# A change to a kernel

A Trainium2 kernel in raw Bass. Each change is traced through the code before it is run; then its result is given, and at the end why.

## The inputs

From the reference program:

~~~python
kernel_name = 'mk_dlrm_tower_d1_rec_r8_01dc1e'
~~~

The reference program's inputs, by name, type and shape:

~~~text
dense_ctx: float32 [1024, 16]
ids: int32 [1024, 32]
tbl_0: float32 [125000, 16]
tbl_1: float32 [1250, 16]
tbl_2: float32 [1000, 16]
tbl_3: float32 [125000, 16]
tbl_4: float32 [125000, 16]
tbl_5: float32 [1250, 16]
tbl_6: float32 [12500, 16]
tbl_7: float32 [1250, 16]
tbl_8: float32 [1000, 16]
tbl_9: float32 [1000, 16]
tbl_10: float32 [1250, 16]
tbl_11: float32 [125000, 16]
tbl_12: float32 [1250, 16]
tbl_13: float32 [12500, 16]
tbl_14: float32 [1250, 16]
tbl_15: float32 [1250, 16]
tbl_16: float32 [1000, 16]
tbl_17: float32 [1000, 16]
tbl_18: float32 [12500, 16]
tbl_19: float32 [125000, 16]
tbl_20: float32 [125000, 16]
tbl_21: float32 [1250, 16]
tbl_22: float32 [125000, 16]
tbl_23: float32 [125000, 16]
tbl_24: float32 [12500, 16]
tbl_25: float32 [125000, 16]
tbl_26: float32 [125000, 16]
tbl_27: float32 [125000, 16]
tbl_28: float32 [12500, 16]
tbl_29: float32 [125000, 16]
tbl_30: float32 [12500, 16]
tbl_31: float32 [1000, 16]
W_top1: float32 [272, 512]
b_top1: float32 [512]
W_top2: float32 [512, 256]
b_top2: float32 [256]
W_top3: float32 [256, 1]
L0_rec_W0: float32 [128, 1024]
L0_rec_b0: float32 [128]
L0_rec_W1: float32 [128, 2048]
L0_rec_b1: float32 [128]
L0_rec_W2: float32 [128, 2048]
L0_rec_b2: float32 [128]
~~~

## The kernel

This version passes the check below. Parts that the changes do not touch are left out, as marked.

~~~python
from contextlib import ExitStack
import concourse.bass as bass
from concourse import mybir
ALU = mybir.AluOpType
AXIS = mybir.AxisListType
ACT = mybir.ActivationFunctionType
F32 = mybir.dt.float32
F32R = mybir.dt.float32r
I32 = mybir.dt.int32
U32 = mybir.dt.uint32
P = 128
FIELDS = 32
EMBED = 16
HALF = 64
QUAD = 4
COLS = QUAD * P
TILES_PER_BLOCK = EMBED // QUAD
ITEM = 2
GROUP = 4
CHUNKS = FIELDS * HALF // P
GROUPS = CHUNKS // GROUP
ITEMS = CHUNKS // ITEM
XROWS = FIELDS + FIELDS // 2
DENSE = 16
COPY = 32
RUN = 8
WRAP = FIELDS - 2
BYTES = 4
TOP1, TOP2 = 512, 256
def number(t):
    return TILES_PER_BLOCK * t[0] + t[1]
def after(t, n):
    return (t[0], t[1] + n)
def uses_of_parity(t):
    return TILES_PER_BLOCK // 2 * t[0] + t[1] // 2 + 1
TAIL = (0, -1)
SLOT = [(1, 0), (1, 1), (2, 0), (1, 2), (2, 1), (1, 3), (0, 0), (2, 2), TAIL, (1, 4), (0, 1),
        (2, 3), (1, 5), (2, 4), (1, 6), (2, 5), (1, 7), (2, 6), (2, 7)]
EARLY = {-1: [TAIL, (0, 0), (0, 1)],
         0: [(1, 0), (1, 1), (1, 2), (1, 3), (1, 4), (0, 0), TAIL, (1, 5), (0, 1), (1, 6), (1, 7)]}
START = 2
WHOLE, BY_POOL, BY_DVE = range(3)
SPLIT = (BY_POOL, BY_DVE)
RING = (4, 4, 2)
WHOLE2 = (2, 6)
LAST_BY_DVE = [(2, 2), (2, 5), (2, 7)]
ADD_KEPT_AFTER = (1, 1)
KEPT = 4
FOLD_KEPT_AFTER = (2, 2)
LOOKUPS_AFTER = ((0, 0, 2, 0, 1, 2, 3), (0, 0, 1, 1, 1, 2, 2))
LOOKUPS_FIRST = (0, 1)
def kind_of(item, last):
    if item[0] < 2 or item == WHOLE2:
        return WHOLE
    return BY_DVE if last and item in LAST_BY_DVE else BY_POOL
FIRST_UNITS = {(2, 1): (1, 0, 0), (2, 3): (1, 0, 1), (2, 5): (1, 0, 2), (2, 7): (1, 0, 3)}
UNITS = [(1, 0, 0), (1, 0, 1), (1, 0, 2), (1, 0, 3), (2, 0, 0), (1, 1, 0), (1, 1, 1), (1, 1, 2), (1, 1, 3),
         (2, 0, 1), (2, 1, 0), (3, 0, 0), (2, 1, 1), (3, 1, 0)]
def units_to(unit, layers=(1, 2, 3)):
    return len([u for u in UNITS[:UNITS.index(unit) + 1] if u[0] in layers])
def slot_items(n, tiles):
    tile = {0: n + 1, 1: n, 2: n - 1}
    return [x for x in EARLY.get(n, SLOT) if 0 <= tile[x[0]] < tiles]
def of_kind(items, kind, last=False):
    return [x for x in items if x != TAIL and kind_of(x, last) == kind]
class Plan:
    def __init__(self, tiles):
        self.tiles = tiles
        self.steady = [len(of_kind(SLOT, kind)) for kind in (WHOLE, *SPLIT)]
        assert all(TILES_PER_BLOCK * n % ring == 0 for n, ring in zip(self.steady, RING))
    def items(self, s):
        return slot_items(number(s), self.tiles) if isinstance(s[0], int) else SLOT
    def is_last(self, s):
        return isinstance(s[0], int) and number(s) == self.tiles
    def kind(self, s, item):
        return kind_of(item, self.is_last(s))
    def before(self, kind, n):
        return sum(len(of_kind(slot_items(m, self.tiles), kind)) for m in range(-1, n))
    def rank(self, s, item):
        return of_kind(self.items(s), self.kind(s, item), self.is_last(s)).index(item)
    def entry(self, s, item):
        kind = self.kind(s, item)
        if isinstance(s[0], int):
            return self.before(kind, number(s)) + self.rank(s, item)
        return TILES_PER_BLOCK * self.steady[kind] * s[0] + self.before(kind, s[1]) + self.rank(s, item)
    def place(self, s, item, ring):
        kind = self.kind(s, item)
        if isinstance(s[0], int):
            return self.entry(s, item) % ring[kind]
        return (self.before(kind, s[1]) + self.rank(s, item)) % ring[kind]
def dlrm_tower(nc, dense_ctx, ids, tables, w_top1, b_top1, w_top2, b_top2, w_top3,
               w0, b0, w1, b1, w2, b2, xcols, out):
    batch = ids.shape[0]
    BLOCKS = batch // P
    TILES = BLOCKS * TILES_PER_BLOCK
    assert len(tables) == FIELDS
    plan = Plan(TILES)
    LAST0, LAST1, LAST2 = (0, GROUP // ITEM - 1), (1, ITEMS - 1), (2, ITEMS - 1)
    with ExitStack() as ctx:
        def sb(name, shape, dt=F32):
            return ctx.enter_context(nc.sbuf_tensor(name, shape, dt))
        def sb_at(name, shape, dt=F32):
            size = BYTES
            for n in shape[1:]:
                size *= n
            tensor = sb(name, shape, dt)
            return tensor, nc.sbuf_base - size
        def over(name, shape, dt, address):
            return nc.alloc_sbuf_tensor_at(name, shape, dt, offset=address)
        def ps(name, shape):
            return ctx.enter_context(nc.psum_tensor(name, shape, F32))
        def sem(name):
            return ctx.enter_context(nc.semaphore(name))
        w0T = sb("w0T", [P, GROUP, P])
        w0T_tail = sb("w0T_tail", [P, P], F32R)
        w1T = sb("w1T", [P, CHUNKS, P])
        w2T_high = sb("w2T_high", [P, CHUNKS, P], F32R)
        w2T_low = sb("w2T_low", [P, CHUNKS, P], F32R)
        w2T_whole = sb("w2T_whole", [P, ITEM, P])
        wt3 = sb("wt3", [P, TOP2 // P])
        dense_parts = sb("dense_parts", [P, batch], F32R)
        wt_dense_parts = sb("wt_dense_parts", [P, TOP1], F32R)
        ident = sb("ident", [P, P])
        bias0 = sb("bias0", [P, 1])
        bias1 = sb("bias1", [P, 1])
        bias_kept = sb("bias_kept", [P, 1])
        bias_last = sb("bias_last", [P, 1])
        neg_last = sb("neg_last", [P, 1])
        last_tiles = sb("last_tiles", [P, 1])
        bt1 = sb("bt1", [P, TOP1 // P])
        bt2 = sb("bt2", [P, TOP2 // P])
        ids_sb = sb("ids_sb", [P, BLOCKS, FIELDS], I32)
        ids_now = sb("ids_now", [P, FIELDS], I32)
        emb, emb_at = sb_at("emb", [P, FIELDS, EMBED])
# ... lines 135 to 139 left out
        spread, spread_at = zip(*[sb_at(f"spread{p}", [P, CHUNKS, COLS]) for p in range(2)])
# ... lines 141 to 144 left out
        high = [None] + [[sb(f"high{kind}{r}", [P, ITEM, COLS], F32R) for r in range(RING[kind])]
                         for kind in SPLIT]
        unsplit, low = [None], [None]
        for kind in SPLIT:
# ... lines 149 to 162 left out
        WT = [P, 2 * TOP1]
        wt1 = over("wt1", WT, F32, shifted_at)
        wt1_low = over("wt1_low", WT, F32R, shifted_at)
        wt1_high = over("wt1_high", WT, F32R, shifted_at + 2 * TOP1 * BYTES)
        wt2 = over("wt2", WT, F32, emb_at)
        wt2_low = over("wt2_low", WT, F32R, emb_at)
        wt2_high = over("wt2_high", WT, F32R, four_times_at)
        hidden1 = over("hidden1", [P, 2 * TOP1 // P, TOP1], F32, spread_at[0])
        hidden1_low = over("hidden1_low", [P, 2 * TOP1 // P, TOP1], F32R, spread_at[0])
        hidden1_high = over("hidden1_high", [P, 2 * TOP1 // P, TOP1], F32R, spread_at[0] + 2 * TOP1 // P * TOP1 * BYTES)
        y0 = ps("y0", [P, COLS])
        y1 = ps("y1", [P, COLS])
        y2 = [ps(f"y2_{p}", [P, COLS]) for p in range(2)]
        h0 = [ps(f"h0_{p}", [P, COLS]) for p in range(2)]
        h1 = ps("h1", [P, COLS])
        xT = ps("xT", [P, COLS])
        prep = [bank[:, :].rearrange("p (a b) -> p a b", b=P) for bank in y2]
        s_ids = sem("s_ids")
        s_w0 = sem("s_w0")
        s_w1 = sem("s_w1")
        s_w2 = sem("s_w2")
        s_ordered = sem("s_ordered")
        s_dense = sem("s_dense")
        s_biases = sem("s_biases")
        s_wt1 = sem("s_wt1")
        s_wt2 = sem("s_wt2")
# ... lines 189 to 208 left out
        s_xrows = sem("s_xrows")
        s_xcols = sem("s_xcols")
        s_unwrapped = sem("s_unwrapped")
        s_rotated = sem("s_rotated")
        s_first = sem("s_first")
        s_first_rows = sem("s_first_rows")
        s_shifted = sem("s_shifted")
        s_shifted_tail = sem("s_shifted_tail")
        s_spread = [[sem(f"s_spread{p}{g}") for g in range(GROUPS)] for p in range(2)]
        s_made = [sem(f"s_made{kind}") for kind in (WHOLE, *SPLIT)]
        s_high = [None] + [sem(f"s_high{kind}") for kind in SPLIT]
        s_low = [None] + [sem(f"s_low{kind}") for kind in SPLIT]
        s_used = [sem(f"s_used{kind}") for kind in (WHOLE, *SPLIT)]
        s_tail = sem("s_tail")
        s_tail_high = sem("s_tail_high")
        s_tail_low = sem("s_tail_low")
        s_tail_used = sem("s_tail_used")
        s_h0 = sem("s_h0")
        s_h1 = sem("s_h1")
        s_kept0 = sem("s_kept0")
        s_kept1 = sem("s_kept1")
        s_sum_kept = sem("s_sum_kept")
        s_sum2 = sem("s_sum2")
        s_z = sem("s_z")
        s_top_high = sem("s_top_high")
# ... lines 234 to 238 left out
        s_out = sem("s_out")
        flat = lambda ap: ap.rearrange("p a b -> p (a b)")
        w1_raw = flat(spread[0][:, 0:6, :])
        w2_raw = flat(spread[0][:, 6:12, :])
        w0_raw = flat(spread[0][:, 12:14, :])
        w0_wide = flat(spread[1][:, 9:13, :])
        w0_dist = flat(spread[0][:, 14:16, :])
        w_turned = [flat(prod[r][:, :, :]) for r in range(4)]
        dense_wide = flat(spread[1][:, 0:2, :]).rearrange("p (n c) -> p n c", c=P)
        wt_dense = spread[1][:, 2, :]
        unwrapped = flat(spread[1][:, 3:4, :])[:, 0:QUAD * XROWS]
        rotated = [spread[1][:, 4 + c, :] for c in range(GROUP + 1)]
        first_shifted = [y1, y2[0], y2[1], h1, h0[1]]
        FIRST_ORDER = [GROUP, 0, 1, 2, 3]
        y_rows = [acc_kept, acc_last]
        unit_bank = {(1, 0, 0): y0, (1, 0, 1): y1, (1, 0, 2): h0[0], (1, 0, 3): h0[1],
                     (1, 1, 0): y1, (1, 1, 1): h0[0], (1, 1, 2): h0[1], (1, 1, 3): h1,
                     (2, 0, 0): xT, (2, 0, 1): y0, (2, 1, 0): xT, (2, 1, 1): y0,
                     (3, 0, 0): y2[0], (3, 1, 0): y2[1]}
        PREP_GROUPS = 2 + 2 * GROUPS
        block = ctx.enter_context(nc.Block())
        @block.sync
        def _(sp):
            sp.dma_start(ids_sb[:, :, :], ids.rearrange("(n p) f -> p n f", p=P)).then_inc(s_ids, 16)
            sp.dma_start(w0_raw, w0[:, :]).then_inc(s_w0, 16)
            ALL, MORE = FIELDS * HALF, (CHUNKS + WRAP - FIELDS) * HALF
            for to, of in ((slice(0, ALL), slice(0, ALL)), (slice(ALL, ALL + MORE), slice(0, MORE))):
                sp.dma_start(w1_raw[0:HALF, to], w1[HALF:P, of]).then_inc(s_w1, 16)
                sp.dma_start(w1_raw[HALF:P, to], w1[0:HALF, of]).then_inc(s_w1, 16)
            for to, of in ((slice(0, ALL), slice(0, ALL)), (slice(ALL, ALL + MORE), slice(0, MORE))):
                sp.dma_start(w2_raw[:, to], w2[:, of]).then_inc(s_w2, 16)
            for to, of in ((bias0[HALF:P, :], b0[HALF:P]), (bias1[0:HALF, :], b1[HALF:P]),
                           (bias_kept[0:HALF, :], b0[0:HALF]), (bias_kept[HALF:P, :], b1[0:HALF]),
                           (bias_last[:, :], b2)):
                sp.dma_start(to, of.rearrange("(p a) -> p a", a=1)).then_inc(s_biases, 16)
            def load_shifted(t):
                sp.wait_ge(s_xrows, number(t) + 1)
# ... lines 276 to 288 left out
            def load_spread(t, g):
                x = xcols[number(t)]
                k = t[1]
                if not (isinstance(t[0], int) and number(t) < 2):
                    item = (2, GROUP // ITEM * (g + 1) - 1)
                    sp.wait_ge(s_made[plan.kind(after(t, -1), item)], plan.entry(after(t, -1), item) + 1)
                sp.dma_start(spread[k % 2][:, GROUP * g:GROUP * (g + 1), :],
                             bass.AP(x.tensor, x.offset + GROUP * g * COLS,
                                     [[2 * COLS, P // RUN], [0, RUN], [1, GROUP * COLS]])
                             ).then_inc(s_spread[k % 2][g], 16)
            def load_factors(t):
                load_shifted(t)
                if not isinstance(t[0], int) or number(t) >= 1:
                    load_spread(after(t, -1), GROUPS - 1)
                for g in range(GROUPS - 1):
                    load_spread(t, g)
# ... lines 305 to 322 left out
            load_spread((BLOCKS - 1, START + 1), GROUPS - 1)
            sp.wait_ge(s_made[WHOLE], plan.entry((BLOCKS - 1, TILES_PER_BLOCK - 2), LAST0) + 1)
            sp.dma_start(wt1[:, :].rearrange("p (c n) -> p c n", n=TOP1),
                         w_top1[0:2 * P, :].rearrange("(c p) n -> p c n", p=P)).then_inc(s_wt1, 16)
# ... lines 327 to 335 left out
        def _(pool):
# ... lines 337 to 342 left out
            def next_ids(b):
                pool.tensor_copy(ids_now[:, :], ids_sb[:, bass.ds(b, 1), :]).then_inc(s_now, 1)
                pool.wait_ge(s_now, b + 1)
                pool.sem_inc(s_block, 1)
            def begin(b):
                pool.wait_ge(s_looked, 16 * FIELDS * b)
                pool.wait_ge(s_emb, b)
                next_ids(b)
            def look_up(f):
                pool.indirect_dma_start(
                    out=looked_up[:, f, :], out_offset=None, in_=tables[f][:, :],
                    in_offset=bass.IndirectOffsetOnAxis(ap=ids_now[:, f:f + 1].bitcast(U32), axis=0),
                ).then_inc(s_looked, 16)
            def split_low(s, item):
                e, kind = plan.entry(s, item), BY_POOL
                pool.wait_ge(s_high[kind], e + 1)
                r = plan.place(s, item, RING)
                pool.tensor_tensor(low[kind][r][:, :, :], unsplit[kind][r][:, :, :],
                                   high[kind][r][:, :, :].bitcast(F32), ALU.subtract).then_inc(s_low[kind], 1)
            def split_tail(s):
                pool.wait_ge(s_tail_high, number(s) + 2)
                pool.wait_ge(s_tail_used, number(s) + 1)
                pool.tensor_tensor(tail_parts[:, :], tail[:, :], tail_high[:, :].bitcast(F32),
                                   ALU.subtract).then_inc(s_tail_low, 1)
            def slot(s):
                quarter = (s[1] + 2) % TILES_PER_BLOCK
                b = s[0] + (s[1] + 2) // TILES_PER_BLOCK + 1
                left = list(range(FIELDS // TILES_PER_BLOCK)) if not isinstance(b, int) or b < BLOCKS else []
                items = plan.items(s)
                mine = of_kind(items, BY_POOL, plan.is_last(s))
                def look_up_some(count):
                    for _ in range(count):
                        if left:
                            look_up(FIELDS // TILES_PER_BLOCK * quarter + left.pop(0))
                if TAIL in items and not mine:
                    split_tail(s)
                if mine:
                    look_up_some(LOOKUPS_FIRST[quarter > 0])
                for n, item in enumerate(mine):
                    split_low(s, item)
                    if TAIL in items and item == (2, 2):
                        split_tail(s)
                    if item == (2, 2) and left and quarter == 0:
                        begin(b)
                    look_up_some(LOOKUPS_AFTER[quarter > 0][n])
                for f in left:
                    look_up(FIELDS // TILES_PER_BLOCK * quarter + f)
# ... lines 390 to 403 left out
        def _(pe):
            def turn(n, chunks, rows, source):
                if n >= 2:
                    pe.wait_ge(s_stored, n - 1)
                for c in range(chunks):
                    last = pe.transpose(prep[n % 2][0:rows, c, :], source(c), ident[:, :])
                last.then_inc(s_turned, 1)
            pe.wait_ge(s_ident, 1)
            pe.wait_ge(s_sym, 10)
# ... lines 413 to 419 left out
            for b in range(BLOCKS):
                last = pe.transpose((y0, y1)[b // GROUP][:, P * (b % GROUP):P * (b % GROUP + 1)], dense_wide[:, b, :],
                                    ident[:, :])
            last.then_inc(s_denseT, 1)
            def turn_x(t):
                pe.wait_ge(s_four, number(t) + 1)
                if not (isinstance(t[0], int) and number(t) == 0):
                    pe.wait_ge(s_xrows, number(t))
                    pe.wait_ge(s_made[WHOLE], plan.entry(after(t, -2), LAST0) + 1)
                for e in range(QUAD):
                    last = pe.transpose(xT[:, P * e:P * (e + 1)],
                                        four_times[:, e, :, :].rearrange("p a f -> p (a f)"), ident[:, :])
                last.then_inc(s_xT, 1)
            def accumulator(s, layer):
                return y2[(s[1] - 1) % 2] if layer == 2 else (y0, y1)[layer]
            def begin_layer(s, layer):
                if layer == 0:
                    pe.wait_ge(s_kept0, number(s) + 1)
                elif layer == 1:
                    pe.wait_ge(s_kept1, number(s))
                elif not isinstance(s[0], int) or number(s) >= 2:
                    pe.wait_ge(s_sum2, number(s) - 2 + 1)
            def multiply(s, item):
                layer, n = item
                y = accumulator(s, layer)
                if n == 0:
                    begin_layer(s, layer)
                e, kind = plan.entry(s, item), plan.kind(s, item)
                if kind == WHOLE:
                    z = prod[plan.place(s, item, RING)]
                    pe.wait_ge(s_made[kind], e + 1)
                    for c in range(ITEM):
                        w = w2T_whole[:, c, :] if layer == 2 else (w0T, w1T)[layer][:, ITEM * n + c, :]
                        last = pe.matmul(y[:, :], w, z[:, c, :], start=(n == 0 and c == 0),
                                         stop=(item in (LAST0, LAST1) and c == ITEM - 1))
                    last.then_inc(s_used[kind], 1)
                else:
                    z = high[kind][plan.place(s, item, RING)]
                    pe.wait_ge(s_high[kind], e + 1)
                    for c in range(ITEM):
                        for w in (w2T_high, w2T_low):
                            pe.matmul(y[:, :], w[:, ITEM * n + c, :], z[:, c, :],
                                      start=(n == 0 and c == 0 and w is w2T_high), stop=False)
            def multiply_low(s, item):
                layer, n = item
                if item == TAIL:
                    pe.wait_ge(s_tail_low, number(s) + 2)
                    pe.matmul(y0[:, :], w0T_tail[:, :], tail_parts[:, :], start=False, stop=False).then_inc(s_tail_used, 1)
                    return
                kind = plan.kind(s, item)
                z = low[kind][plan.place(s, item, RING)]
                pe.wait_ge(s_low[kind], plan.entry(s, item) + 1)
                for c in range(ITEM):
                    last = pe.matmul(accumulator(s, layer)[:, :], w2T_high[:, ITEM * n + c, :],
                                     z[:, c, :], start=False, stop=(item == LAST2 and c == ITEM - 1))
                last.then_inc(s_used[kind], 1)
            def slot(s, between={}):
                items = plan.items(s)
                nxt = after(s, 2)
                turn_after = (2, 4) if (2, 4) in items else items[-1]
                waiting = None
                for item in items:
                    if item != TAIL:
                        multiply(s, item)
                    if waiting:
                        multiply_low(s, waiting)
                    waiting = item if item == TAIL or plan.kind(s, item) != WHOLE else None
                    if item in between:
                        first_unit(between[item])
                    if item == turn_after and (not isinstance(s[0], int) or number(nxt) < TILES):
                        if waiting and item == items[-1]:
                            multiply_low(s, waiting)
                            waiting = None
                        turn_x(nxt)
                if waiting:
                    multiply_low(s, waiting)
            turn_x((0, 0))
            pe.wait_ge(s_dense_parts, 1)
            for n, c in enumerate(FIRST_ORDER):
                pe.wait_ge(s_rotated, n + 1)
                for e in range(QUAD):
                    last = pe.transpose(first_shifted[c][:, P * e:P * (e + 1)], rotated[c][:, P * e:P * (e + 1)], ident[:, :])
                last.then_inc(s_first, 1)
            for k in range(-1, START):
                slot((0, k))
# ... lines 505 to 507 left out
            def three_passes(y, w_high, w_low, z_high, z_low, start=False, stop=False):
                pe.matmul(y, w_high, z_high, start=start, stop=False)
                pe.matmul(y, w_low, z_high, start=False, stop=False)
                return pe.matmul(y, w_high, z_low, start=False, stop=stop)
            def top1(unit, col):
                _, n, m = unit
                rows = slice(TOP1 * n, TOP1 * (n + 1))
                cols = slice(TOP1 * col + P * m, TOP1 * col + P * (m + 1))
                return three_passes(unit_bank[unit][:, :], wt1_high[:, cols], wt1_low[:, cols],
                                    z_high[n][col][:, :], z_low[col][:, rows], stop=(col == 1))
            def top1_dense(unit):
                _, n, m = unit
                pe.matmul(unit_bank[unit][:, :], wt_dense_parts[:, P * m:P * (m + 1)],
                          dense_parts[:, TOP1 * n:TOP1 * (n + 1)], start=True, stop=False)
            def top2(unit):
# ... lines 523 to 527 left out
                for c in range(TOP1 // P):
                    cols = slice(TOP2 * c + P * m, TOP2 * c + P * (m + 1))
                    of = TOP1 // P * n + c
                    last = three_passes(unit_bank[unit][:, :], wt2_high[:, cols], wt2_low[:, cols],
                                        hidden1_high[:, of, :], hidden1_low[:, of, :],
                                        start=(c == 0), stop=(c == TOP1 // P - 1))
                last.then_inc(s_top, 1)
            def top3(unit):
                _, n, _ = unit
                pe.wait_ge(s_relu, units_to((2, n, 1), (1, 2)))
                pe.wait_ge(s_sum2, TILES - 1 + n + 1)
                for c in range(TOP2 // P):
                    last = pe.matmul(unit_bank[unit][0:1, :], wt3[:, c:c + 1], prod[2 * n + c][:, 0, :],
                                     start=(c == 0), stop=(c == TOP2 // P - 1))
                last.then_inc(s_top, 1)
            def first_unit(unit):
                if unit == (1, 0, 0):
                    pe.wait_ge(s_top_high, 3)
                    pe.wait_ge(s_top_low, 3)
                    pe.wait_ge(s_kept1, TILES)
                top1_dense(unit)
                top1(unit, 0)
                top1(unit, 1).then_inc(s_top, 1)
# ... lines 551 to 553 left out
            second = [u for u in UNITS if u[:2] == (1, 1)]
            pe.wait_ge(s_made[plan.kind((BLOCKS - 1, TILES_PER_BLOCK), LAST2)],
                       plan.entry((BLOCKS - 1, TILES_PER_BLOCK), LAST2) + 1)
            pe.wait_ge(s_top_high, 5)
# ... lines 558 to 574 left out
        def _(act):
            TOP_HIGH_AFTER = {(TILES - 1, (2, 2)): (0, 1), (TILES - 1, (2, 3)): (2,), (TILES - 1, (2, 4)): (3,),
                              (TILES, (2, 4)): (4,)}
            RELU_AFTER = {(TILES, (2, 3)): (1, 0, 0), (TILES, (2, 5)): (1, 0, 1), (TILES, (2, 7)): (1, 0, 2)}
            for r, (raw, s_w, landed) in enumerate(((w1_raw, s_w1, 64), (w1_raw, s_w1, 64), (w2_raw, s_w2, 32), (w2_raw, s_w2, 32))):
                act.wait_ge(s_w, landed)
                for half in range(2):
                    first = (2 * GROUP * (r % 2) + CHUNKS * half) * HALF
                    last = act.copy(w_turned[r].rearrange("p (c h i j) -> p h c i j", h=2, i=HALF // RUN, j=RUN)[:, half],
                                    bass.AP(raw.tensor, raw.offset + first,
                                            [list(raw.ap[0]), [HALF, 2 * GROUP], [2 * HALF + RUN, HALF // RUN], [1, RUN]]))
                last.then_inc(s_ordered, 1)
            act.wait_ge(s_biases, 5 * 16)
            act.wait_ge(s_zero, 1)
# ... lines 589 to 591 left out
            act.wait_ge(s_dense, 16 * 2 * P // COPY)
            act.copy(wt_dense_parts[:, :], wt_dense).then_inc(s_dense_high, 1)
            def take_rows(t):
                b = t[0] + t[1] // TILES_PER_BLOCK
                act.wait_ge(s_looked, 16 * FIELDS * (b + 1))
                act.copy(emb[:, :, :], looked_up[:, :, :]).then_inc(s_emb, 1)
            def repeat_fields(t):
                q = t[1] % TILES_PER_BLOCK
                act.wait_ge(s_emb, t[0] + t[1] // TILES_PER_BLOCK + 1)
                act.wait_ge(s_xT, number(t))
                act.copy(four_times[:, :, :, :],
                         emb[:, :, QUAD * q:QUAD * (q + 1)].rearrange("p f e -> p e f").unsqueeze(2).to_broadcast(
                             [P, QUAD, GROUP, FIELDS])).then_inc(s_four, 1)
            def take_x(t):
                act.wait_ge(s_xT, number(t) + 1)
                act.wait_ge(s_xcols, 16 * number(t))
                act.copy(xrows[:, :], xT[0:XROWS, :]).then_inc(s_xrows, 1)
            def go_on(h, y, half, bias, s_h):
                lanes = slice(half * HALF, half * HALF + HALF)
                for to in (slice(0, HALF), slice(HALF, P)):
                    last = act.activation(h[to, :], y[lanes, :], ACT.Relu, bias=bias[lanes, :])
                last.then_inc(s_h, 1)
            def keep(t, y, half, s_kept):
                lanes = slice(half * HALF, half * HALF + HALF)
                act.activation(kept[t[1] % KEPT][lanes, :], y[lanes, :], ACT.Relu,
                               bias=bias_kept[lanes, :]).then_inc(s_kept, 1)
            def split_high(s, item):
                e, kind = plan.entry(s, item), plan.kind(s, item)
                act.wait_ge(s_made[kind], e + 1)
                r = plan.place(s, item, RING)
                act.copy(high[kind][r][:, :, :], unsplit[kind][r][:, :, :]).then_inc(s_high[kind], 1)
            def next_h0(s):
                act.wait_ge(s_used[WHOLE], plan.entry(s, LAST0) + 1)
                go_on(h0[(s[1] + 1) % 2], y0, 1, bias0, s_h0)
                if not isinstance(s[0], int) or number(s) >= 2:
                    act.wait_ge(s_sum_kept, number(s) - 1)
                keep(after(s, 1), y0, 0, s_kept0)
            def slot(s):
                items = plan.items(s)
                nxt = after(s, 2)
                more = not isinstance(s[0], int) or number(nxt) < TILES
                ready_after = (2, 2) if (2, 2) in items else (0, 0)
                h0_after = (2, 4) if (2, 4) in items else None
                x_after = (2, 5) if (2, 5) in items else None
                for item in items:
                    if item == TAIL:
                        act.wait_ge(s_tail, number(s) + 2)
                        act.wait_ge(s_tail_low, number(s) + 1)
                        act.copy(tail[0:HALF, :].bitcast(F32R), tail[0:HALF, :])
                        act.copy(tail_high[HALF:P, :], tail[HALF:P, :]).then_inc(s_tail_high, 1)
                    elif plan.kind(s, item) != WHOLE:
                        split_high(s, item)
                    if isinstance(s[0], int) and (number(s), item) in TOP_HIGH_AFTER:
                        for part in TOP_HIGH_AFTER[number(s), item]:
                            top_high(part)
                    if isinstance(s[0], int) and (number(s), item) in RELU_AFTER:
                        if item == (2, 3):
                            act.wait_ge(s_top_b, 3 * 16)
                        relu(RELU_AFTER[number(s), item])
                    if more and item == x_after:
                        take_x(nxt)
                    if item == h0_after and LAST0 in items:
                        next_h0(s)
                    if more and item == ready_after:
                        if nxt[1] % TILES_PER_BLOCK == 0:
                            take_rows(nxt)
                        repeat_fields(nxt)
                if h0_after is None and LAST0 in items:
                    next_h0(s)
                if more and x_after is None:
                    take_x(nxt)
                if LAST1 in items:
                    act.wait_ge(s_used[WHOLE], plan.entry(s, LAST1) + 1)
                    if LAST2 in items:
                        act.wait_ge(s_made[plan.kind(s, LAST2)], plan.entry(s, LAST2) + 1)
                    go_on(h1, y1, 0, bias1, s_h1)
                    keep(s, y1, 1, s_kept1)
            def top_high(part):
                n, col = part // 4, part % 4 % 2
                if part in (0, 1, 4):
# ... lines 672 to 682 left out
                else:
                    act.wait_ge(s_z, 2 * BLOCKS + col)
                    copy = act.copy(z_high[1][col][:, :], (z_kept, z_last)[col][:, TOP1:2 * TOP1])
                copy.then_inc(s_top_high, 1)
            def relu(unit):
                layer, n, m = unit
                act.wait_ge(s_top, units_to(unit))
                bank = unit_bank[unit][:, :]
                if layer == 1:
                    of = TOP1 // P * n + m
                    act.activation(hidden1[:, of, :], bank, ACT.Relu, bias=bt1[:, m:m + 1])
                    act.activation(hidden1_high[:, of, :], bank, ACT.Relu, bias=bt1[:, m:m + 1]).then_inc(s_relu, 1)
                else:
                    act.activation(prod[2 * n + m][:, 0, :], bank, ACT.Relu, bias=bt2[:, m:m + 1]).then_inc(s_relu, 1)
# ... lines 697 to 699 left out
            for n, c in enumerate(FIRST_ORDER):
                act.wait_ge(s_first, n + 1)
                act.copy(shifted_tail[:, :] if c == GROUP else shifted[:, c, :], first_shifted[c][:, :]).then_inc(
                    s_first_rows, 1)
            for k in range(-1, START):
# ... lines 705 to 716 left out
        def _(dve):
# ... lines 718 to 726 left out
            def diagonal(ap, width, start, count):
                return bass.AP(ap.tensor, ap.offset + start, [list(ap.ap[0]), [width + 1, count]])
            H = FIELDS // 2
# ... lines 730 to 745 left out
            homes += [w2T_high[:, GROUP * g:GROUP * (g + 1), :] for g in range(GROUPS)]
            lows = {2 + GROUPS + g: w2T_low[:, GROUP * g:GROUP * (g + 1), :] for g in range(GROUPS)}
            for n, home in enumerate(homes):
                dve.wait_ge(s_turned, n + 1)
                source = prep[1][:, 0, :] if n == 1 else prep[n % 2]
                if n == 1:
                    dve.tensor_copy(home, source).then_inc(s_tail_w, 1)
                    dve.wait_ge(s_tail_w, 1)
                    for quarter in (1, 3):
                        lanes = slice(FIELDS * quarter, FIELDS * (quarter + 1))
                        last = dve.tensor_tensor(w0T_tail[lanes, :], source[lanes, :],
                                                 w0T_tail[lanes, :].bitcast(F32), ALU.subtract)
                    last.then_inc(s_stored, 1)
                elif n in lows:
                    if WHOLE2[1] // (GROUP // ITEM) == n - 2 - GROUPS:
                        of = ITEM * WHOLE2[1] % GROUP
                        dve.tensor_copy(w2T_whole[:, :, :], source[:, of:of + ITEM, :])
                    dve.tensor_copy(home, source).then_inc(s_w_high, 1)
                    dve.wait_ge(s_w_high, sorted(lows).index(n) + 1)
                    dve.tensor_tensor(lows[n], source, home.bitcast(F32), ALU.subtract).then_inc(s_stored, 1)
                else:
                    dve.tensor_copy(home, source).then_inc(s_stored, 1)
            dve.wait_ge(s_biases, 5 * 16)
            dve.tensor_scalar(neg_last[:, :], bias_last[:, :], -1.0, None, ALU.mult).then_inc(s_neg, 1)
            dve.tensor_scalar(last_tiles[:, :], bias_last[:, :], float(TILES_PER_BLOCK), None, ALU.mult).then_inc(s_neg, 1)
            dve.wait_ge(s_neg, 2)
            dve.wait_ge(s_stored, PREP_GROUPS)
            dve.wait_ge(s_dense_high, 1)
            for lanes in (slice(COPY, 2 * COPY), slice(3 * COPY, P)):
# ... lines 775 to 778 left out
            dve.tensor_tensor(wt_dense_parts[HALF:P, :], wt_dense[HALF:P, :], wt_dense_parts[HALF:P, :].bitcast(F32),
                              ALU.subtract).then_inc(s_dense_parts, 1)
            dve.sem_inc(s_sum2, 1)
            dve.sem_inc(s_z, 1)
# ... lines 783 to 793 left out
            def multiply(s, item):
                layer, n = item
                t = after(s, {0: 1, 1: 0, 2: -1}[layer])
                if isinstance(s[0], int) and number(s) == -1:
                    dve.wait_ge(s_first_rows, {TAIL: 1, (0, 0): 3, (0, 1): 5}[item])
                elif item == (0, 0):
                    dve.wait_ge(s_shifted, 16 * GROUP * number(t))
                if item == (0, 0):
                    dve.wait_ge(s_xT, number(t) + 1)
                if item == TAIL:
                    if not isinstance(t[0], int) or number(t) > 0:
                        dve.wait_ge(s_shifted_tail, 16 * GROUP * number(t))
                    dve.wait_ge(s_tail_low, number(t))
                    dve.tensor_tensor(tail[:, :], shifted_tail[:, :], xT[:, :], ALU.mult).then_inc(s_tail, 1)
                    return
                x = shifted if layer == 0 else spread[t[1] % 2]
                b = (xT, h0[t[1] % 2], h1)[layer]
                if layer == 1:
                    if n == 0:
                        dve.wait_ge(s_h0, number(t) + 1)
                    if n % (GROUP // ITEM) == 0:
                        dve.wait_ge(s_spread[t[1] % 2][n // (GROUP // ITEM)], 16 * uses_of_parity(t))
                if item == (2, 0):
                    dve.wait_ge(s_h1, number(t) + 1)
                e, kind = plan.entry(s, item), plan.kind(s, item)
                if not isinstance(e, int) or e >= RING[kind]:
                    dve.wait_ge(s_used[kind], e - RING[kind] + 1)
                r = plan.place(s, item, RING)
                z = prod[r][:, :, :] if kind == WHOLE else unsplit[kind][r][:, :, :]
                dve.tensor_tensor(z, x[:, ITEM * n:ITEM * (n + 1), :],
                                  b[:, :].unsqueeze(1).to_broadcast([P, ITEM, COLS]), ALU.mult).then_inc(s_made[kind], 1)
            def split_low(s, item):
                e, kind = plan.entry(s, item), BY_DVE
                dve.wait_ge(s_high[kind], e + 1)
                r = plan.place(s, item, RING)
                dve.tensor_tensor(low[kind][r][:, :, :], unsplit[kind][r][:, :, :],
                                  high[kind][r][:, :, :].bitcast(F32), ALU.subtract).then_inc(s_low[kind], 1)
            def first_of_block(t, col):
                if t[1] % TILES_PER_BLOCK:
                    return False
                b = t[0] + t[1] // TILES_PER_BLOCK
                if not isinstance(b, int) or b > 0:
                    dve.wait_ge(s_z, 2 * b + col)
                return True
            def add_kept(t):
                dve.wait_ge(s_kept0, number(t) + 1)
                dve.wait_ge(s_kept1, number(t) + 1)
                z = kept[t[1] % KEPT]
                if first_of_block(t, 0):
                    dve.tensor_copy(acc_kept[:, :], z[:, :]).then_inc(s_sum_kept, 1)
                else:
                    dve.wait_ge(s_sum_kept, number(t))
                    dve.tensor_tensor(acc_kept[:, :], acc_kept[:, :], z[:, :], ALU.add).then_inc(s_sum_kept, 1)
            def add_last(t):
                dve.wait_ge(s_used[plan.kind(after(t, 1), LAST2)], plan.entry(after(t, 1), LAST2) + 1)
                y = y2[t[1] % 2]
                if first_of_block(t, 1):
                    dve.tensor_scalar(acc_last[:, :], y[:, :], neg_last[:, :], last_tiles[:, :],
                                      ALU.max, ALU.add).then_inc(s_sum2, 1)
                else:
                    dve.wait_ge(s_sum2, number(t) + 1)
                    dve.scalar_tensor_tensor(out=acc_last[:, :], in0=y[:, :], scalar=neg_last[:, :],
                                             in1=acc_last[:, :], op0=ALU.max, op1=ALU.add).then_inc(s_sum2, 1)
            def fold(acc, z, t):
                b = t[0] + t[1] // TILES_PER_BLOCK
                dve.tensor_reduce(z[:, bass.ds(P * b, P)], acc[:, :].rearrange("p (e b) -> p b e", b=P),
                                  AXIS.X, ALU.add).then_inc(s_z, 1)
            def fold_kept(t):
                if t[1] % TILES_PER_BLOCK == TILES_PER_BLOCK - 1:
                    dve.wait_ge(s_sum_kept, number(t) + 1)
                    fold(acc_kept, z_kept, t)
            def fold_last(t):
                if t[1] % TILES_PER_BLOCK == TILES_PER_BLOCK - 1:
                    dve.wait_ge(s_sum2, number(t) + 1 + 1)
                    fold(acc_last, z_last, t)
            TOP_LOW_AFTER = {(TILES - 1, (2, 4)): (0, 1), (TILES - 1, (2, 5)): (2,), (TILES - 1, (2, 6)): (3,),
                             (TILES, (2, 5)): (4,)}
            HIDDEN_AFTER = {(TILES, (2, 4)): (1, 0, 0), (TILES, (2, 6)): (1, 0, 1), (TILES, (2, 7)): (1, 0, 2)}
            def top_low(part):
                dve.wait_ge(s_top_high, part + 1)
                n, col = part // 4, part % 2
                if part in (2, 3):
                    low, raw, high = ((wt1_low, wt1, wt1_high), (wt2_low, wt2, wt2_high))[part - 2]
                    dve.tensor_tensor(low[:, :], raw[:, :], high[:, :].bitcast(F32), ALU.subtract).then_inc(s_top_low, 1)
                else:
                    rows = slice(TOP1 * n, TOP1 * (n + 1))
                    dve.tensor_tensor(z_low[col][:, rows], (z_kept, z_last)[col][:, rows],
                                      z_high[n][col][:, :].bitcast(F32), ALU.subtract).then_inc(s_top_low, 1)
            def hidden_low(unit):
                _, n, m = unit
                dve.wait_ge(s_relu, units_to(unit, (1, 2)))
                of = TOP1 // P * n + m
                dve.tensor_tensor(hidden1_low[:, of, :], hidden1[:, of, :], hidden1_high[:, of, :].bitcast(F32),
                                  ALU.subtract).then_inc(s_hidden_low, 1)
            def slot(s):
                waiting = None
                items = plan.items(s)
                for item in items:
                    mine = item != TAIL and plan.kind(s, item) == BY_DVE
                    multiply(s, item)
                    if waiting:
                        split_low(s, waiting)
                    waiting = item if mine else None
                    if s[1] >= START and item == ADD_KEPT_AFTER:
                        add_kept(after(s, -2))
                    if s[1] >= START and item == FOLD_KEPT_AFTER:
                        fold_kept(after(s, -2))
                    if plan.is_last(s) and item == (2, 0):
                        add_kept(after(s, -2))
                    if plan.is_last(s) and item == (2, 3):
                        add_kept(after(s, -1))
                        fold_kept(after(s, -1))
                    if item == (2, 3) and s[1] >= START:
                        add_last(after(s, -2))
                    if isinstance(s[0], int) and (number(s), item) in TOP_LOW_AFTER:
                        for part in TOP_LOW_AFTER[number(s), item]:
                            top_low(part)
                    if isinstance(s[0], int) and (number(s), item) in HIDDEN_AFTER:
                        hidden_low(HIDDEN_AFTER[number(s), item])
                    if item == (2, 4) and s[1] >= START:
                        fold_last(after(s, -2))
                if waiting:
                    split_low(s, waiting)
# ... lines 917 to 929 left out
            for n in range(2):
                dve.wait_ge(s_top, units_to((3, n, 0)))
                dve.tensor_copy(y_rows[n][0:1, :], unit_bank[3, n, 0][0:1, :]).then_inc(s_row, 1)
TABLES = FIELDS
def kernel(**inputs):
# ... lines 935 to 939 left out
    def dram(name):
        a = np.ascontiguousarray(inputs[name])
        arrays["in_" + name] = a
        return nc.dram_tensor("in_" + name, a.shape, mybir.dt.from_np(a.dtype), kind="ExternalInput").ap()
# ... lines 944 to 946 left out
    xcols = nc.dram_tensor("xcols", (tiles, XROWS, COLS), F32, kind="Internal").ap()
    out = nc.dram_tensor("out", (batch, 1), F32, kind="ExternalOutput").ap()
# ... lines 949 to 954 left out
~~~

## The check

Each version is built for the chip and then run in the instruction-level simulator with its race detector on. The run must end, and the outputs must be finite and agree with the reference within bounds. A version can fail by a data race, a semaphore race, a deadlock, NaN or inf, wrong values, a read of memory that it has not written, or a refusal by the build. The simulator fills memory that was never written with NaN and refuses most reads of bytes that still belong to an earlier tile. The race detector takes semaphore waits and drains, with what follows from them, as order. Queue order serves between TensorE's matmuls and transposes, except in the row-tile case below; on another engine it does not order a compute instruction's write after an earlier compute instruction's read, whatever the distance. It also counts as data races, when nothing orders them, two engines on one PSUM bank and 32-partition quadrant, reads included; two matmuls from different row tiles of one tiling mode into one bank and quadrant; and two Pool instructions in which different Q7 cores both read or both write the same 16 partitions, the cores being counted from each operand's start partition. A wait on an engine's compute instruction covers its earlier compute instructions. Most reads of SBUF or PSUM bytes last written under another tensor's name are refused, padding included.

## Change 1, to the kernel above

~~~diff
--- before.py
+++ after.py
@@ -36,13 +36,14 @@
 TAIL = (0, -1)
 SLOT = [(1, 0), (1, 1), (2, 0), (1, 2), (2, 1), (1, 3), (0, 0), (2, 2), TAIL, (1, 4), (0, 1),
         (2, 3), (1, 5), (2, 4), (1, 6), (2, 5), (1, 7), (2, 6), (2, 7)]
+MADE = SLOT[:-3] + [(2, 6), (1, 7), (2, 7)]
 EARLY = {-1: [TAIL, (0, 0), (0, 1)],
          0: [(1, 0), (1, 1), (1, 2), (1, 3), (1, 4), (0, 0), TAIL, (1, 5), (0, 1), (1, 6), (1, 7)]}
 START = 2
 WHOLE, BY_POOL, BY_DVE = range(3)
 SPLIT = (BY_POOL, BY_DVE)
 RING = (4, 4, 2)
-WHOLE2 = (2, 6)
+IN_PARTS = (2, 6)
 LAST_BY_DVE = [(2, 2), (2, 5), (2, 7)]
 ADD_KEPT_AFTER = (1, 1)
 KEPT = 4
@@ -50,9 +51,9 @@
 LOOKUPS_AFTER = ((0, 0, 2, 0, 1, 2, 3), (0, 0, 1, 1, 1, 2, 2))
 LOOKUPS_FIRST = (0, 1)
 def kind_of(item, last):
-    if item[0] < 2 or item == WHOLE2:
+    if item[0] < 2:
         return WHOLE
-    return BY_DVE if last and item in LAST_BY_DVE else BY_POOL
+    return BY_DVE if item in (LAST_BY_DVE if last else [IN_PARTS]) else BY_POOL
 FIRST_UNITS = {(2, 1): (1, 0, 0), (2, 3): (1, 0, 1), (2, 5): (1, 0, 2), (2, 7): (1, 0, 3)}
 UNITS = [(1, 0, 0), (1, 0, 1), (1, 0, 2), (1, 0, 3), (2, 0, 0), (1, 1, 0), (1, 1, 1), (1, 1, 2), (1, 1, 3),
          (2, 0, 1), (2, 1, 0), (3, 0, 0), (2, 1, 1), (3, 1, 0)]
@@ -61,6 +62,8 @@
 def slot_items(n, tiles):
     tile = {0: n + 1, 1: n, 2: n - 1}
     return [x for x in EARLY.get(n, SLOT) if 0 <= tile[x[0]] < tiles]
+def made_items(items):
+    return [x for x in MADE if x in items] if IN_PARTS in items else items
 def of_kind(items, kind, last=False):
     return [x for x in items if x != TAIL and kind_of(x, last) == kind]
 class Plan:
@@ -116,7 +119,6 @@
         w1T = sb("w1T", [P, CHUNKS, P])
         w2T_high = sb("w2T_high", [P, CHUNKS, P], F32R)
         w2T_low = sb("w2T_low", [P, CHUNKS, P], F32R)
-        w2T_whole = sb("w2T_whole", [P, ITEM, P])
         wt3 = sb("wt3", [P, TOP2 // P])
         dense_parts = sb("dense_parts", [P, batch], F32R)
         wt_dense_parts = sb("wt_dense_parts", [P, TOP1], F32R)
@@ -173,7 +175,8 @@
         y0 = ps("y0", [P, COLS])
         y1 = ps("y1", [P, COLS])
         y2 = [ps(f"y2_{p}", [P, COLS]) for p in range(2)]
-        h0 = [ps(f"h0_{p}", [P, COLS]) for p in range(2)]
+        h0 = ps("h0", [P, COLS])
+        part = ps("part", [P, COLS])
         h1 = ps("h1", [P, COLS])
         xT = ps("xT", [P, COLS])
         prep = [bank[:, :].rearrange("p (a b) -> p a b", b=P) for bank in y2]
@@ -218,6 +221,8 @@
         s_made = [sem(f"s_made{kind}") for kind in (WHOLE, *SPLIT)]
         s_high = [None] + [sem(f"s_high{kind}") for kind in SPLIT]
         s_low = [None] + [sem(f"s_low{kind}") for kind in SPLIT]
+        s_part = sem("s_part")
+        s_part_high = sem("s_part_high")
         s_used = [sem(f"s_used{kind}") for kind in (WHOLE, *SPLIT)]
         s_tail = sem("s_tail")
         s_tail_high = sem("s_tail_high")
@@ -248,11 +253,11 @@
         wt_dense = spread[1][:, 2, :]
         unwrapped = flat(spread[1][:, 3:4, :])[:, 0:QUAD * XROWS]
         rotated = [spread[1][:, 4 + c, :] for c in range(GROUP + 1)]
-        first_shifted = [y1, y2[0], y2[1], h1, h0[1]]
+        first_shifted = [y1, y2[0], y2[1], h1, part]
         FIRST_ORDER = [GROUP, 0, 1, 2, 3]
         y_rows = [acc_kept, acc_last]
-        unit_bank = {(1, 0, 0): y0, (1, 0, 1): y1, (1, 0, 2): h0[0], (1, 0, 3): h0[1],
-                     (1, 1, 0): y1, (1, 1, 1): h0[0], (1, 1, 2): h0[1], (1, 1, 3): h1,
+        unit_bank = {(1, 0, 0): y0, (1, 0, 1): y1, (1, 0, 2): h0, (1, 0, 3): part,
+                     (1, 1, 0): y1, (1, 1, 1): h0, (1, 1, 2): part, (1, 1, 3): h1,
                      (2, 0, 0): xT, (2, 0, 1): y0, (2, 1, 0): xT, (2, 1, 1): y0,
                      (3, 0, 0): y2[0], (3, 1, 0): y2[1]}
         PREP_GROUPS = 2 + 2 * GROUPS
@@ -449,7 +454,7 @@
                     z = prod[plan.place(s, item, RING)]
                     pe.wait_ge(s_made[kind], e + 1)
                     for c in range(ITEM):
-                        w = w2T_whole[:, c, :] if layer == 2 else (w0T, w1T)[layer][:, ITEM * n + c, :]
+                        w = (w0T, w1T)[layer][:, ITEM * n + c, :]
                         last = pe.matmul(y[:, :], w, z[:, c, :], start=(n == 0 and c == 0),
                                          stop=(item in (LAST0, LAST1) and c == ITEM - 1))
                     last.then_inc(s_used[kind], 1)
@@ -620,9 +625,16 @@
                 act.wait_ge(s_made[kind], e + 1)
                 r = plan.place(s, item, RING)
                 act.copy(high[kind][r][:, :, :], unsplit[kind][r][:, :, :]).then_inc(s_high[kind], 1)
+            def part_high(s, c):
+                e = plan.entry(s, IN_PARTS)
+                act.wait_ge((s_part, s_made[BY_DVE])[c], e + 1)
+                to = high[BY_DVE][plan.place(s, IN_PARTS, RING)]
+                act.copy(to[:, c, :], part[:, :]).then_inc((s_part_high, s_high[BY_DVE])[c], 1)
             def next_h0(s):
                 act.wait_ge(s_used[WHOLE], plan.entry(s, LAST0) + 1)
-                go_on(h0[(s[1] + 1) % 2], y0, 1, bias0, s_h0)
+                if LAST1 in plan.items(s):
+                    act.wait_ge(s_made[WHOLE], plan.entry(s, LAST1) + 1)
+                go_on(h0, y0, 1, bias0, s_h0)
                 if not isinstance(s[0], int) or number(s) >= 2:
                     act.wait_ge(s_sum_kept, number(s) - 1)
                 keep(after(s, 1), y0, 0, s_kept0)
@@ -631,15 +643,20 @@
                 nxt = after(s, 2)
                 more = not isinstance(s[0], int) or number(nxt) < TILES
                 ready_after = (2, 2) if (2, 2) in items else (0, 0)
-                h0_after = (2, 4) if (2, 4) in items else None
+                h0_after = (1, 7) if (2, 4) in items else None
                 x_after = (2, 5) if (2, 5) in items else None
-                for item in items:
+                last_slot = plan.is_last(s)
+                for item in made_items(items):
                     if item == TAIL:
                         act.wait_ge(s_tail, number(s) + 2)
                         act.wait_ge(s_tail_low, number(s) + 1)
                         act.copy(tail[0:HALF, :].bitcast(F32R), tail[0:HALF, :])
                         act.copy(tail_high[HALF:P, :], tail[HALF:P, :]).then_inc(s_tail_high, 1)
+                    elif item == IN_PARTS and not last_slot:
+                        part_high(s, 0)
                     elif plan.kind(s, item) != WHOLE:
+                        if item == LAST2 and not last_slot:
+                            part_high(s, 1)
                         split_high(s, item)
                     if isinstance(s[0], int) and (number(s), item) in TOP_HIGH_AFTER:
                         for part in TOP_HIGH_AFTER[number(s), item]:
@@ -757,9 +774,6 @@
                                                  w0T_tail[lanes, :].bitcast(F32), ALU.subtract)
                     last.then_inc(s_stored, 1)
                 elif n in lows:
-                    if WHOLE2[1] // (GROUP // ITEM) == n - 2 - GROUPS:
-                        of = ITEM * WHOLE2[1] % GROUP
-                        dve.tensor_copy(w2T_whole[:, :, :], source[:, of:of + ITEM, :])
                     dve.tensor_copy(home, source).then_inc(s_w_high, 1)
                     dve.wait_ge(s_w_high, sorted(lows).index(n) + 1)
                     dve.tensor_tensor(lows[n], source, home.bitcast(F32), ALU.subtract).then_inc(s_stored, 1)
@@ -807,7 +821,7 @@
                     dve.tensor_tensor(tail[:, :], shifted_tail[:, :], xT[:, :], ALU.mult).then_inc(s_tail, 1)
                     return
                 x = shifted if layer == 0 else spread[t[1] % 2]
-                b = (xT, h0[t[1] % 2], h1)[layer]
+                b = (xT, h0, h1)[layer]
                 if layer == 1:
                     if n == 0:
                         dve.wait_ge(s_h0, number(t) + 1)
@@ -822,6 +836,20 @@
                 z = prod[r][:, :, :] if kind == WHOLE else unsplit[kind][r][:, :, :]
                 dve.tensor_tensor(z, x[:, ITEM * n:ITEM * (n + 1), :],
                                   b[:, :].unsqueeze(1).to_broadcast([P, ITEM, COLS]), ALU.mult).then_inc(s_made[kind], 1)
+            def make_part(s, c):
+                e = plan.entry(s, IN_PARTS)
+                if c == 0 and (not isinstance(e, int) or e >= RING[BY_DVE]):
+                    dve.wait_ge(s_used[BY_DVE], e - RING[BY_DVE] + 1)
+                dve.tensor_tensor(part[:, :], spread[(s[1] - 1) % 2][:, ITEM * IN_PARTS[1] + c, :], h1[:, :],
+                                  ALU.mult).then_inc((s_part, s_made[BY_DVE])[c], 1)
+            def part_low(s, c):
+                e = plan.entry(s, IN_PARTS)
+                dve.wait_ge((s_part_high, s_high[BY_DVE])[c], e + 1)
+                r = plan.place(s, IN_PARTS, RING)
+                last = dve.tensor_tensor(low[BY_DVE][r][:, c, :], part[:, :], high[BY_DVE][r][:, c, :].bitcast(F32),
+                                         ALU.subtract)
+                if c == ITEM - 1:
+                    last.then_inc(s_low[BY_DVE], 1)
             def split_low(s, item):
                 e, kind = plan.entry(s, item), BY_DVE
                 dve.wait_ge(s_high[kind], e + 1)
~~~

### Trace

1. The hunks in order.
- Constants: adds `MADE` (SLOT with `(2, 6)` before `(1, 7)`), renames `WHOLE2` to `IN_PARTS`, and makes `kind_of` give `(2, 6)` BY_DVE outside the last slot.
- Helpers: adds `made_items`.
- SBUF: drops `w2T_whole`.
- PSUM: `h0[0]`, `h0[1]` become single banks `h0` and `part`.
- Semaphores: adds `s_part`, `s_part_high`.
- Bank tables: `first_shifted` and `unit_bank` renamed to match.
- PE: the whole path takes weights from `w0T`/`w1T` only.
- ACT: adds `part_high`, an extra wait in `next_h0`, `h0_after` moved to `(1, 7)`, a loop over `made_items(items)`, and `part_high` calls in the slot.
- DVE prep: drops the `w2T_whole` copy.
- DVE `multiply`: `h0` without parity.
- DVE: defines `make_part` and `part_low`.

2. Ring arithmetic. In SLOT, WHOLE is now 8 layer-1 items plus 2 layer-0 items, so 10. BY_POOL is `(2,0)` to `(2,5)` and `(2,7)`, so 7. BY_DVE is 1. The assert checks 40 % 4, 28 % 4 and 4 % 2, all 0. Pool's `LOOKUPS_AFTER` rows have 7 entries for 7 items. In the last slot, `(2,6)` falls to BY_POOL because `LAST_BY_DVE` does not list it. Pool then has `(2,0)`, `(2,1)`, `(2,3)`, `(2,4)`, `(2,6)`, which is 5 entries, within 7.

3. Removed `w2T_whole`. Could PE still reach it for layer 2? The whole path is taken only for `kind == WHOLE`, and `kind_of` returns WHOLE only when `item[0] < 2`. The tuple `(w0T, w1T)[layer]` is therefore indexed with 0 or 1. Item `(2,6)` now uses `w2T_high` and `w2T_low` at chunks 12 and 13, stored in prep by `homes` and `lows`. The removed copy carried no wait of its own, and the `s_w_high` wait stays.

4. Single `h0`. Slot -1: ACT's `next_h0` writes `h0` at the end; `(1,7)` is not in EARLY[-1], so there is no new wait and no earlier reader. Slot 0: DVE reads `h0` in `(1,0)` to `(1,7)` after `dve.wait_ge(s_h0, number(t) + 1)`, with value 1. ACT then reaches `next_h0` after its loop, because `h0_after` is None. It waits `act.wait_ge(s_made[WHOLE], plan.entry(s, LAST1) + 1)`. Slot -1 made 2 whole items, and slot 0 makes 10, with `(1,7)` at rank 9, so the entry is 11 and the wait is for 12. That is the completion of the last DVE read of the bank, so the overwrite is ordered.

Could that wait stall slot 0? DVE's `(1,7)` needs only its ring slot, freed by PE through `s_used[WHOLE]` as whole items proceed, and its spread. PE's eight layer-1 items in slot 0 do not wait on the `h0` that ACT is about to write. Slot 0 drains.

5. `part` at the start. PE transposes `rotated[GROUP]` into it and increments `s_first`; ACT copies it out after `act.wait_ge(s_first, n + 1)`. The role is the one that `h0[1]` had, under a new name, and PE is its first writer.

6. `part_high`. For `c = 0` it runs `act.wait_ge((s_part, s_made[BY_DVE])[c], e + 1)`, which is a wait on `s_part`. Which instruction raises `s_part`? The only increment printed is in `make_part`: `ALU.mult).then_inc((s_part, s_made[BY_DVE])[c], 1)` with c = 0. The question becomes who calls `make_part`.

7. Callers on DVE. The diff's last hunk ends at `def split_low`. DVE's `slot` is printed in full and no hunk touches it. It runs `for item in items:`, then `multiply(s, item)`, then `if waiting: split_low(s, waiting)`, then `waiting = item if mine else None`. It names neither `make_part` nor `part_low`, and iterates `plan.items(s)`, not `made_items`. `multiply` has no branch for `IN_PARTS` either. Could a left-out line call them? Lines 917 to 929 follow `slot`, after both halves of every slot are already emitted by it. Nothing printed calls either function.

8. First slot with `(2,6)`. EARLY covers -1 and 0 and holds no layer-2 item. Slot 1 uses SLOT with tile[2] = 0, so `(2,6)` is present. The entry is before(BY_DVE, 1) + 0 = 0, so `e + 1` is 1.
- DVE: does `(1,7)`, then `multiply(s, (2,6))`, which writes `unsplit[BY_DVE][0]` and sets `s_made[BY_DVE]` to 1. `mine` is true, so `waiting = (2,6)`. After `multiply(s, (2,7))` it runs `split_low`, which waits `dve.wait_ge(s_high[kind], e + 1)`, so `s_high[BY_DVE] >= 1`.
- ACT: walks MADE; after `(2,5)` and `take_x` it meets `item == IN_PARTS and not last_slot` and calls `part_high(s, 0)`, which waits `s_part >= 1`. `s_part` is 0.
- PE: `multiply(s, (2,6))` takes the split path and waits `s_high[BY_DVE] >= 1`.

9. Who raises `s_high[BY_DVE]`? Either `split_high`, which ACT's `elif` does not reach for `(2,6)` in this slot, or `part_high(s, 1)`, which sits later in ACT's program under `item == LAST2`. ACT's stream is in order and is held at the `s_part` wait. Thus ACT waits on `s_part`, DVE waits on `s_high[BY_DVE]` behind ACT, and PE waits on the same. Even were DVE not held, no instruction ever increments `s_part`, so ACT's wait cannot be met.

10. Anything met before slot 1's `(2,6)`? MADE equals SLOT up to `(2,5)`, so ACT's tail and `split_high` order is unchanged there. The `next_h0` of slot 1 is now after `(1,7)`, behind the stall. Pool's splits follow `s_high[BY_POOL]`, raised as usual. Two semaphores are added and SBUF shrinks by one buffer. Partly left out: top2, top_high, load_shifted and kernel; none of these is needed for the stall. The operand `to[:, c, :]` is a legal [128, 512] SBUF output, and `part[:, :]` a legal PSUM read for ScalarE.

11. A read of `part` as stale data, or an unwritten `low` half, would need ACT to pass the wait, so neither is reached. Steps 2 to 5 show no earlier fault. The new wait of `part_high` on `s_part` has a definition on the producing side and no call, so the certain failure is the stall of ACT, DVE and PE in slot 1, on every schedule. The forecast is a deadlock.

Verdict before the run: it deadlocks (chance of passing: 3 in 100).

### Result

The version deadlocked.

~~~text
DeadlockException: Deadlock detected!
simulate(): machine quiescent with 32 timeline(s) still parked — deadlock:
  core 0 I-1239: parked on SemWait { wait: SyncWait { sync_type: semaphore, id: 149, ant_name: Some("s_high2"), wait_mode: sem_ge_imm, wait_value: Some(1), wait_reg: None }, receive_overhead_ns: 29 }
  core 0 I-201: parked on SemWait { wait: SyncWait { sync_type: semaphore, id: 146, ant_name: Some("s_made1"), wait_mode: sem_ge_reg, wait_value: None, wait_reg: Some("SP_tmp_198") }, receive_overhead_ns: 0 }
  core 0 I-2322: parked on SemWait { wait: SyncWait { sync_type: semaphore, id: 152, ant_name: Some("s_part"), wait_mode: sem_ge_imm, wait_value: Some(1), wait_reg: None }, receive_overhead_ns: 8 }
  core 0 I-2878: parked on SemWait { wait: SyncWait { sync_type: semaphore, id: 149, ant
~~~

## Trying a fix

Steps 7 to 9 found it: I-2322 parked on `s_part` at 1 is ACT's wait, I-1239 on `s_high2` at 1 waits behind it. The repair must call both helpers in DVE's `slot`, and order chunk 0's last read of `part` before chunk 1's write.

~~~diff
--- before.py
+++ after.py
@@ -224,4 +224,5 @@
         s_part = sem("s_part")
         s_part_high = sem("s_part_high")
+        s_part_low = sem("s_part_low")
         s_used = [sem(f"s_used{kind}") for kind in (WHOLE, *SPLIT)]
         s_tail = sem("s_tail")
@@ -841,4 +842,6 @@
                 if c == 0 and (not isinstance(e, int) or e >= RING[BY_DVE]):
                     dve.wait_ge(s_used[BY_DVE], e - RING[BY_DVE] + 1)
+                if c == 1:
+                    dve.wait_ge(s_part_low, e + 1)
                 dve.tensor_tensor(part[:, :], spread[(s[1] - 1) % 2][:, ITEM * IN_PARTS[1] + c, :], h1[:, :],
                                   ALU.mult).then_inc((s_part, s_made[BY_DVE])[c], 1)
@@ -849,6 +852,5 @@
                 last = dve.tensor_tensor(low[BY_DVE][r][:, c, :], part[:, :], high[BY_DVE][r][:, c, :].bitcast(F32),
                                          ALU.subtract)
-                if c == ITEM - 1:
-                    last.then_inc(s_low[BY_DVE], 1)
+                last.then_inc((s_part_low, s_low[BY_DVE])[c], 1)
             def split_low(s, item):
                 e, kind = plan.entry(s, item), BY_DVE
@@ -917,7 +919,16 @@
                 waiting = None
                 items = plan.items(s)
-                for item in items:
-                    mine = item != TAIL and plan.kind(s, item) == BY_DVE
-                    multiply(s, item)
+                in_parts = IN_PARTS in items and not plan.is_last(s)
+                for item in made_items(items):
+                    mine = item != TAIL and plan.kind(s, item) == BY_DVE and plan.is_last(s)
+                    if in_parts and item == IN_PARTS:
+                        make_part(s, 0)
+                    else:
+                        multiply(s, item)
+                    if in_parts and item == LAST1:
+                        part_low(s, 0)
+                        make_part(s, 1)
+                    if in_parts and item == LAST2:
+                        part_low(s, 1)
                     if waiting:
                         split_low(s, waiting)
~~~

DVE now raises `s_part` before ACT needs it, makes `(1, 7)` before `next_h0` waits on it, and makes chunk 1 before `(2, 7)`, whose count frees `spread` and `h1`. `s_part_low` orders the reuse of `part` within a slot; `add_last`'s wait on `s_used` orders it between slots. The remaining risks are one more semaphore, left-out overlays, and a cycle through `take_x`, though none shows in the printed order. Chance of passing: 84 in 100.

The patched version passed the check.

The patched version passed, which confirms that the two functions lacked their calls and that the new order runs without a cycle. No run tested `s_part_low` alone, nor was the patched version run on a chip. The patch cures the fault and gives up no part of the change; DVE only waits for its own `part_low(s, 0)` before it refills `part`. Within `slot`, `add_last` comes before `make_part(s, 0)` where `s[1] >= START`; that every slot after slot 1 is called with such an `s[1]` rests on left-out lines.

## Why change 1 failed

The rule comes from the code: a wait for a count needs an increment that some engine really issues, and a function that is only defined issues none. A chip would hang too (not run); the Trainium skill's page on debugging hangs names unsatisfiable semaphore waits. Before the change `(2, 6)` was WHOLE: DVE's `multiply` made it in `prod` and raised `s_made[WHOLE]`, and ACT never split it.

The trace in hindsight. The forecast was right, for the real cause. Steps 6 and 7 decided it: one increment of `s_part`, in a function without a caller. Step 8 gave the value 1 for both waits.

Step 7 is false where it says of lines 917 to 929 that they come "after both halves of every slot are already emitted by it". The printed text only defines DVE's `slot`; no call of it is printed before those lines, so its calls likely lie there. That those lines hold no call of `make_part` follows from the diff: the name is new in change 1 and no hunk touches those lines.

The failing run reached the stall with no earlier fault reported, and the patched version's pass shows that the stall hid no further fault that the added calls and `s_part_low` leave open to the check.

To carry over. When a change adds a semaphore with a producing function on one engine and a wait on another, look for a call of the producer that the producing engine's program really reaches, and check that the orders in which the engines walk the items close no cycle of waits; the orders need not be the same, since PE still walks `SLOT` order in the patched version. Where the calls reuse one buffer, check also that its last read is ordered before its next write.
